# A change to a kernel

A Trainium2 kernel in raw Bass. Each change is traced through the code before it is run; then its result is given, and at the end why.

## The inputs

From the reference program:

~~~python
kernel_name = 'mk_prb_d1_jaxref_r4_c44b06'
~~~

The reference program's inputs, by name, type and shape:

~~~text
L0_attn_x: float32 [2, 2048, 256]
L0_attn_W_Q: float32 [16, 64, 256]
L0_attn_b_Q: float32 [16, 64]
L0_attn_W_K: float32 [16, 64, 256]
L0_attn_b_K: float32 [16, 64]
L0_attn_W_V: float32 [16, 64, 256]
L0_attn_b_V: float32 [16, 64]
L0_attn_W_O: float32 [16, 256, 64]
L0_attn_b_O: float32 [256]
L0_ffn_router_weight: float32 [32, 256]
L0_ffn_e_score_correction_bias: float32 [32]
L0_ffn_gate_up_proj: float32 [32, 256, 256]
L0_ffn_down_proj: float32 [32, 256, 128]
L0_ffn_shared_gate: float32 [512, 256]
L0_ffn_shared_up: float32 [512, 256]
L0_ffn_shared_down: float32 [256, 512]
~~~

## The kernel

This version passes the check below. Parts that the changes do not touch are left out, as marked.

~~~python
from contextlib import ExitStack
import concourse.bass as bass
from concourse import mybir
F32 = mybir.dt.float32
F32R = mybir.dt.float32r
BF16 = mybir.dt.bfloat16
U32 = mybir.dt.uint32
ALU = mybir.AluOpType
ACT = mybir.ActivationFunctionType
AX = mybir.AxisListType
P = 128
B, T, D = 2, 2048, 256
TOK = B * T
NT = TOK // P
DK = D // P
H, DH = 16, 64
E, K = 32, 8
I, SI = 128, 512
CAP = 512
LIMIT, SCALE, EPS = 7.0, 2.5, 1e-5
CH = 512
NC = TOK // CH
TPC = CH // P
NS = T // P
SLOTS = E * CAP
def wait_pos(eng, sem, value):
    if not isinstance(value, int) or value > 0:
        eng.wait_ge(sem, value)
def wait_apart(eng, sem, value, passed):
    if isinstance(value, int):
        wait_pos(eng, sem, value)
    else:
        eng.wait_ge(sem, value)
        eng.sem_inc(passed, 1)
class Memory:
    def __init__(self, nc, stack, tag):
        self.nc, self.stack, self.tag = nc, stack, tag
    def sb(self, name, shape, dt=F32):
        return self.stack.enter_context(self.nc.sbuf_tensor(f"{self.tag}_{name}", shape, dt))
    def ps(self, name, shape, dt=F32):
        return self.stack.enter_context(self.nc.psum_tensor(f"{self.tag}_{name}", shape, dt))
    def sem(self, name):
        return self.stack.enter_context(self.nc.semaphore(f"{self.tag}_{name}"))
    def sems(self, name, n):
        return [self.sem(f"{name}{i}") for i in range(n)]
def project_and_route(nc, io, scr, keep):
    with ExitStack() as stack:
# ... lines 48 to 77 left out
        top = m.sb("top", [P, NT, K])
# ... lines 79 to 90 left out
        base = key[:, :, :].rearrange("p t e -> p (t e)").rearrange("p (t d) -> p t d", d=D)
# ... lines 92 to 110 left out
        staged = m.sem("staged")
        scattered = m.sems("scattered", 2)
        qk_ready = m.sem("qk_ready")
        qk_hi = m.sem("qk_hi")
        qk_lo = m.sem("qk_lo")
        qk_stored = m.sems("qk_stored", 4)
        v_ready = m.sem("v_ready")
        v_summed = m.sem("v_summed")
        v_hi = m.sem("v_hi")
        v_lo = m.sem("v_lo")
        v_stored = m.sems("v_stored", 2)
        gu_ready = m.sem("gu_ready")
        silu_done = m.sem("silu_done")
# ... lines 124 to 126 left out
        base_stored = m.sem("base_stored")
        sp_waits, pool_waits = m.sem("sp_waits"), m.sem("pool_waits")
        block = stack.enter_context(nc.Block())
        XG = NT // 4
        ZR = SLOTS // P // 4
        N_WEIGHTS = 12
        def qk_units(c):
            for u in range(H):
                yield c * H + u, u, u % 2, u // 2
        @block.sync
        def _(sp):
            for g in range(4):
                sp.dma_start(x_sb[:, g * XG:(g + 1) * XG, :],
                             io["x"][g * XG * P:(g + 1) * XG * P, :].rearrange("(t p) d -> p t d", p=P)
                             ).then_inc(x_loaded[g], 16)
            for dst, src in ((wr, io["wr"]), (wq, io["wq"]), (wk, io["wk"]), (wv, io["wv"]), (wg, io["wg"]),
                             (wu, io["wu"]), (wd, io["wd"])):
                sp.dma_start(dst[:, :, :], src).then_inc(weights_loaded, 16)
            sp.dma_start(bq[:, :], io["bq"]).then_inc(weights_loaded, 16)
            sp.dma_start(bk[:, :], io["bk"]).then_inc(weights_loaded, 16)
            sp.dma_start(bv[:, :], io["bv"].partition_broadcast(P)).then_inc(weights_loaded, 16)
            sp.dma_start(bo[:, :], io["bo"].partition_broadcast(P)).then_inc(weights_loaded, 16)
            sp.dma_start(eb[:, :], io["eb"].partition_broadcast(P)).then_inc(weights_loaded, 16)
            sp.wait_ge(zero_made, 1)
            for g in range(ZR):
                sp.dma_start(scr["xbuf"].rearrange("(g p r) d -> g p (r d)", p=P, r=4)[g], zeros[:, :]
                             ).then_inc(zero_stored, 16)
            sp.dma_start(scr["ye"][SLOTS:SLOTS + P, :], zeros[:, 0:D]).then_inc(zero_stored, 16)
            def store_qk(c):
                for n, u, is_key, pair in qk_units(c):
                    dst = scr["k" if is_key else "q"]
                    wait_apart(sp, qk_lo, n + 1, sp_waits)
                    for part, src in ((0, part_hi), (1, part_lo)):
                        sp.dma_start(dst[part, pair * P:(pair + 1) * P, bass.ds(c * CH, CH)],
                                     src[:, u % 4, :].bitcast(F32)).then_inc(qk_stored[u % 4], 16)
            with sp.Fori(0, NC) as c:
                store_qk(c)
            for t in range(NT):
                for half in range(2):
                    n = 2 * t + half
                    wait_apart(sp, v_lo, n + 1, sp_waits)
                    sp.dma_start(scr["v"][half * 8:half * 8 + 8, :, t, :].rearrange("h p c -> p h c"),
                                 v_parts[:, half, :, :, :].rearrange("p h a c -> p h (a c)").bitcast(F32)
                                 ).then_inc(v_stored[half], 16)
            with sp.Fori(0, NC) as c:
                wait_apart(sp, base_done, c + 1, sp_waits)
                sp.dma_start(scr["base"][:, bass.ds(c * TPC, TPC), :], base[:, :, :]).then_inc(base_stored, 16)
            for n in range(4):
                sp.wait_ge(qk_stored[n], NC * H // 4 * 32)
            for half in range(2):
                sp.wait_ge(v_stored[half], NT * 16)
            sp.wait_ge(base_stored, NC * 16)
            sp.wait_ge(zero_stored, (ZR + 1) * 16)
        @block.gpsimd
        def _(pool):
            ident, n = keep["ident"], 0
            nc.gpsimd.memset(ident[:, :], 0.0)
            nc.gpsimd.memset(earlier[:, :], 1.0)
            nc.gpsimd.memset(onesb[:, :], 1.0)
            nc.gpsimd.memset(minus_half[:, :], -0.5).then_inc(pool_step, 1)
            pool.wait_ge(pool_step, 1)
            nc.gpsimd.affine_select(out=ident[:, :], in_=ident[:, :], compare_op=ALU.not_equal, fill=1.0,
                                    base=0, pattern=[[-1, P]], channel_multiplier=1)
            nc.gpsimd.affine_select(out=earlier[:, :], in_=earlier[:, :], compare_op=ALU.is_gt, fill=0.0,
                                    base=0, pattern=[[1, P]], channel_multiplier=-1)
            nc.gpsimd.iota(ebase[:, :, :], pattern=[[0, NT], [CAP, E]], base=1, channel_multiplier=0,
                           allow_small_or_imprecise_dtypes=True).then_inc(consts_made, 1)
            for g in range(4):
                tiles = slice(g * XG, (g + 1) * XG)
                wait_apart(pool, moments_done, g + 1, pool_waits)
                nc.gpsimd.tensor_scalar(veps[:, tiles], moments[:, tiles, 1], EPS, None, ALU.add
                                        ).then_inc(pool_step, 1)
                wait_apart(pool, pool_step, g + 2, pool_waits)
                nc.gpsimd.tensor_tensor(rstd[:, tiles], veps[:, tiles], minus_half[:, tiles], ALU.pow
                                        ).then_inc(rstd_done, 1)
            pool.wait_ge(index_done, 1)
            pool.wait_ge(zero_stored, (ZR + 1) * 16)
            def scatter(i):
                for q in range(2):
                    wait_apart(pool, scattered[q], i * (K * 16), pool_waits)
                    nc.gpsimd.tensor_copy(stage_i[:, q, :], keep["index"][:, bass.ds(2 * i + q, 1), :]
                                          .rearrange("p a k -> p (a k)"))
                    nc.gpsimd.tensor_copy(stage_x[:, q, :], xn[:, bass.ds(2 * i + q, 1), :]
                                          .rearrange("p a d -> p (a d)")).then_inc(staged, 1)
                    wait_apart(pool, staged, 2 * i + q + 1, pool_waits)
                    for k in range(K):
                        nc.gpsimd.indirect_dma_start(
                            out=scr["xbuf"][:, :],
                            out_offset=bass.IndirectOffsetOnAxis(ap=stage_i[:, q, k:k + 1], axis=0),
                            in_=stage_x[:, q, :], in_offset=None,
                            bounds_check=SLOTS - 1, oob_is_err=False).then_inc(scattered[q], 16)
            scatter(0)
            with pool.Fori(1, NT // 2) as i:
                scatter(i)
            for q in range(2):
                pool.wait_ge(scattered[q], NT // 2 * K * 16)
        @block.scalar
        def _(act):
            for n in range(2 * NC):
                act.wait_ge(xt_ready, n + 1)
                nc.scalar.copy(xnT[:, n % 2, (n // 2) * CH:(n // 2 + 1) * CH], ps[:, n % 4, :]
                               ).then_inc(xnT_done, 1)
            for half in range(2):
                act.wait_ge(logits_done, half + 1)
                nc.scalar.activation(score[:, half * 16:half * 16 + 16, :],
                                     ps[:, 4 + half, :].rearrange("p (t e) -> p t e", e=E), ACT.Sigmoid
                                     ).then_inc(score_done, 1)
            def qk_high(c):
                for n, u, is_key, pair in qk_units(c):
                    bias = (bk if is_key else bq)[:, pair:pair + 1]
                    act.wait_ge(qk_ready, n + 1)
                    wait_pos(act, qk_stored[u % 4], (c * 4 + u // 4) * 32)
                    nc.scalar.activation(part_hi[:, u % 4, :], ps[:, 4 + u % 4, :], ACT.Identity, bias=bias
                                         ).then_inc(qk_hi, 1)
            qk_high(0)
            with act.Fori(1, NC) as c:
                qk_high(c)
            for n in range(2 * NT):
                act.wait_ge(v_summed, n + 1)
                wait_pos(act, v_stored[n % 2], (n // 2) * 16)
                nc.scalar.copy(v_parts[:, n % 2, :, 0, :],
                               v_sum[:, n % 2, :].rearrange("p (h c) -> p h c", c=DH)).then_inc(v_hi, 1)
            with act.Fori(0, NC) as c:
                for u in range(4):
                    act.wait_ge(gu_ready, c * 4 + u + 1)
                    nc.scalar.activation(silu_g[:, u % 2, :], ps[:, 2 * (u % 2), :], ACT.Silu
                                         ).then_inc(silu_done, 1)
        @block.vector
        def _(dve):
# ... lines 256 to 274 left out
            def link(ins):
                steps[0] += 1
                ins.then_inc(route_step, 1)
                dve.wait_ge(route_step, steps[0])
            dve.wait_ge(score_done, 2)
            dve.wait_ge(weights_loaded, N_WEIGHTS * 16)
            link(nc.vector.tensor_tensor(key[:, :, :], score[:, :, :],
                                         eb[:, :].unsqueeze(1).to_broadcast([P, NT, E]), ALU.add))
            for t in range(NT):
                last = nc.vector.max(top[:, t, :], key[:, t, :])
# ... lines 285 to 291 left out
            link(nc.vector.tensor_tensor(weight[:, :, :], score[:, :, :], mask[:, :, :], ALU.mult))
            link(nc.vector.tensor_reduce(wsum[:, :], weight[:, :, :], AX.X, ALU.add))
            link(nc.vector.tensor_scalar(wsum[:, :], wsum[:, :], 1e-20, None, ALU.add))
            link(nc.vector.reciprocal(wsum[:, :], wsum[:, :]))
            link(nc.vector.tensor_tensor(weight[:, :, :], weight[:, :, :],
# ... lines 297 to 303 left out
            for s in (1, 2, 4, 8, 16):
                nc.vector.tensor_copy(b[:, 0:s, :], a[:, 0:s, :])
                link(nc.vector.tensor_tensor(b[:, s:NT, :], a[:, s:NT, :], a[:, 0:NT - s, :], ALU.add))
                a, b = b, a
            link(nc.vector.tensor_tensor(b[:, :, :], counts, a[:, :, :], ALU.subtract))
# ... lines 309 to 312 left out
            dve.wait_ge(consts_made, 1)
            link(nc.vector.tensor_tensor(a[:, :, :], a[:, :, :], ebase[:, :, :], ALU.add))
            link(nc.vector.tensor_tensor(key[:, :, :], a[:, :, :], b[:, :, :], ALU.mult))
            for t in range(NT):
                last = nc.vector.max(top[:, t, :], key[:, t, :])
            link(last)
            rows = ta[:, 0:K, :].rearrange("p k e -> p (k e)")
            flat = top[:, :, :].rearrange("p t k -> p (t k)")
            link(nc.vector.tensor_scalar(rows, flat, 0.0, float(SLOTS + 1), ALU.is_equal, ALU.mult))
            nc.vector.scalar_tensor_tensor(out=keep["index"][:, :, :].rearrange("p t k -> p (t k)"), in0=rows,
                                           scalar=-1.0, in1=flat, op0=ALU.add, op1=ALU.add
                                           ).then_inc(index_done, 1)
            dve.wait_ge(index_done, 1)
            for k in range(K):
                link(nc.vector.tensor_tensor(ta[:, :, :], key[:, :, :],
                                             top[:, :, k:k + 1].to_broadcast([P, NT, E]), ALU.is_equal))
                link(nc.vector.tensor_tensor(tb[:, :, :], ta[:, :, :], weight[:, :, :], ALU.mult))
                nc.vector.tensor_reduce(keep["gain"][:, :, k:k + 1], tb[:, :, :], AX.X, ALU.add)
            link(nc.vector.tensor_tensor(x_sb[:, :, :], x_sb[:, :, :],
                                         bo[:, :].unsqueeze(1).to_broadcast([P, NT, D]), ALU.add))
            def qk_low(c):
                for n, u, is_key, pair in qk_units(c):
                    bias = (bk if is_key else bq)[:, pair:pair + 1]
                    dve.wait_ge(qk_hi, n + 1)
                    nc.vector.scalar_tensor_tensor(out=part_lo[:, u % 4, :], in0=ps[:, 4 + u % 4, :], scalar=bias,
                                                   in1=part_hi[:, u % 4, :].bitcast(F32), op0=ALU.add,
                                                   op1=ALU.subtract).then_inc(qk_lo, 1)
            with dve.Fori(0, NC) as c:
                qk_low(c)
            def v_low(n):
                dve.wait_ge(v_hi, n + 1)
                nc.vector.tensor_tensor(v_parts[:, n % 2, :, 1, :],
                                        v_sum[:, n % 2, :].rearrange("p (h c) -> p h c", c=DH),
                                        v_parts[:, n % 2, :, 0, :].bitcast(F32), ALU.subtract).then_inc(v_lo, 1)
            for n in range(2 * NT):
                dve.wait_ge(v_ready, n + 1)
                wait_pos(dve, v_lo, n - 1)
                nc.vector.tensor_tensor(v_sum[:, n % 2, :], ps[:, n % 4, :],
                                        bv[:, (n % 2) * 512:(n % 2 + 1) * 512], ALU.add).then_inc(v_summed, 1)
                if n:
                    v_low(n - 1)
            v_low(2 * NT - 1)
            def shared(c):
# ... lines 356 to 363 left out
                for h in range(2):
                    last = nc.vector.tensor_tensor(base[:, 2 * h:2 * h + 2, :],
                                                   ps[:, 4 + h, :].rearrange("p (t d) -> p t d", d=D),
                                                   x_sb[:, bass.ds(c * TPC + 2 * h, 2), :], ALU.add)
                last.then_inc(base_done, 1)
            shared(0)
# ... lines 370 to 372 left out
        def _(pe):
            def logits(c):
                pe.wait_ge(xnT_done, 2 * c + 2)
                for t in range(c * TPC, (c + 1) * TPC):
                    out = ps[:, 4 + t // 16, (t % 16) * E:(t % 16 + 1) * E]
                    for k in range(DK):
                        last = nc.tensor.matmul(out, xnT[:, k, t * P:(t + 1) * P], wr[:, k, :],
                                                start=(k == 0), stop=(k == DK - 1))
                    if t % 16 == 15:
                        last.then_inc(logits_done, 1)
# ... lines 383 to 403 left out
            def qk(c):
                for n, u, is_key, pair in qk_units(c):
                    w = wk if is_key else wq
                    wait_pos(pe, qk_lo, n - 3)
                    for k in range(DK):
                        last = nc.tensor.matmul(ps[:, 4 + u % 4, :], w[:, k, pair * P:(pair + 1) * P],
                                                xnT[:, k, bass.ds(c * CH, CH)],
                                                start=(k == 0), stop=(k == DK - 1))
                    last.then_inc(qk_ready, 1)
# ... lines 413 to 446 left out
def run_experts(nc, io, scr, keep):
    with ExitStack() as stack:
        m = Memory(nc, stack, "ex")
        ps = m.ps("ps", [P, 8, CH])
        CT = CAP // P
# ... lines 452 to 460 left out
        ye = m.sb("ye", [P, 2, CT, D])
        loaded = m.sems("loaded", 2)
        turned = m.sem("turned")
        xeT_done = m.sem("xeT_done")
# ... lines 465 to 471 left out
        ye_done = m.sem("ye_done")
        stored = m.sems("stored", 2)
        sp_waits, pool_waits = m.sem("sp_waits"), m.sem("pool_waits")
        block = stack.enter_context(nc.Block())
        @block.sync
        def _(sp):
            def load(i):
                for q in range(2):
                    e = 2 * i + q
                    wait_apart(sp, turned, 2 * i + q - 1, sp_waits)
                    wait_apart(sp, gu_ready, 2 * i + q - 1, sp_waits)
                    wait_apart(sp, dn_kept, 2 * i + q - 1, sp_waits)
                    sp.dma_start(xe[:, q, :, :], scr["xbuf"][bass.ds(e * CAP, CAP), :]
                                 .rearrange("(t p) d -> p t d", p=P)).then_inc(loaded[q], 16)
                    sp.dma_start(gu[:, q, :, :], io["gu"][bass.ds(e, 1), :, :, :]
                                 .rearrange("a p k o -> p (a k) o")).then_inc(loaded[q], 16)
                    sp.dma_start(dn[:, q, :], io["dn"][bass.ds(e, 1), :, :]
                                 .rearrange("a p d -> p (a d)")).then_inc(loaded[q], 16)
            load(0)
            with sp.Fori(1, E // 2) as i:
                load(i)
        @block.gpsimd
        def _(pool):
            def store(i):
                for q in range(2):
                    e = 2 * i + q
                    wait_apart(pool, ye_done, 2 * i + q + 1, pool_waits)
                    pool.dma_start(scr["ye"][bass.ds(e * CAP, CAP), :].rearrange("(t p) d -> p t d", p=P),
                                   ye[:, q, :, :]).then_inc(stored[q], 16)
            with pool.Fori(0, E // 2) as i:
                store(i)
            for q in range(2):
                pool.wait_ge(stored[q], E // 2 * 16)
        @block.scalar
        def _(act):
            def turn(i, q):
                n = 2 * i + q
                act.wait_ge(turned, n + 1)
                nc.scalar.copy(xeT[:, q, :, :], ps[:, 2 * q:2 * q + 2, :]).then_inc(xeT_done, 1)
            def down(i, q):
                n = 2 * i + q
                act.wait_ge(down_ready, n + 1)
                wait_pos(act, stored[q], i * 16)
                nc.scalar.copy(ye[:, q, :, :].rearrange("p t d -> p (t d)"),
                               ps[:, 2 * q:2 * q + 2, :].rearrange("p b c -> p (b c)")).then_inc(ye_done, 1)
            def silu(i, q):
                n = 2 * i + q
                act.wait_ge(gate_done, n + 1)
                nc.scalar.activation(silu_g[:, q, :], gate[:, q, :], ACT.Silu).then_inc(silu_done, 1)
            for q in range(2):
                turn(0, q)
                silu(0, q)
            def both(i):
                for q in range(2):
                    turn(i, q)
                    down(i - 1, q)
                    silu(i, q)
            both(1)
            with act.Fori(2, E // 2) as i:
                both(i)
            for q in range(2):
                down(E // 2 - 1, q)
        @block.vector
        def _(dve):
            def hidden(i):
                for q in range(2):
                    n = 2 * i + q
                    dve.wait_ge(gu_ready, n + 1)
                    wait_pos(dve, down_ready, n - 1)
                    nc.vector.tensor_copy(dn_old[:, q, :], dn[:, q, :]).then_inc(dn_kept, 1)
                    nc.vector.tensor_scalar(gate[:, q, :], ps[:, 4 + 2 * q, :], LIMIT, None, ALU.min
                                            ).then_inc(gate_done, 1)
                    nc.vector.tensor_scalar(up[:, q, :], ps[:, 5 + 2 * q, :], LIMIT, -LIMIT, ALU.min, ALU.max
                                            ).then_inc(up_done, 1)
                    dve.wait_ge(up_done, n + 1)
                    dve.wait_ge(silu_done, n + 1)
                    nc.vector.tensor_tensor(hid[:, q, :], silu_g[:, q, :], up[:, q, :], ALU.mult
                                            ).then_inc(hid_done, 1)
            hidden(0)
            with dve.Fori(1, E // 2) as i:
                hidden(i)
        @block.tensor
        def _(pe):
            def turn(i, q):
                pe.wait_ge(loaded[q], i * 48 + 48)
                wait_pos(pe, ye_done, 2 * i + q - 3)
                for k in range(DK):
                    for t in range(CT):
                        last = nc.tensor.transpose(ps[:, 2 * q + k, t * P:(t + 1) * P],
                                                   xe[:, q, t, k * P:(k + 1) * P], keep["ident"][:, :])
                last.then_inc(turned, 1)
            def gate_up(i, q):
                n = 2 * i + q
                pe.wait_ge(xeT_done, n + 1)
                wait_pos(pe, up_done, n - 1)
                for side in range(2):
                    for k in range(DK):
                        last = nc.tensor.matmul(ps[:, 4 + 2 * q + side, :], gu[:, q, k, side * I:(side + 1) * I],
                                                xeT[:, q, k, :], start=(k == 0), stop=(k == DK - 1))
                last.then_inc(gu_ready, 1)
            def down(i, q):
                n = 2 * i + q
                pe.wait_ge(hid_done, n + 1)
                pe.wait_ge(dn_kept, n + 1)
                for t in range(CT):
                    last = nc.tensor.matmul(ps[:, 2 * q + t // 2, (t % 2) * D:(t % 2 + 1) * D],
                                            hid[:, q, t * P:(t + 1) * P], dn_old[:, q, :], start=True, stop=True)
                last.then_inc(down_ready, 1)
            for q in range(2):
                turn(0, q)
                gate_up(0, q)
            def both(i):
                for q in range(2):
                    turn(i, q)
                    pe.wait_ge(xeT_done, 2 * i + q + 1)
                    down(i - 1, q)
                    gate_up(i, q)
            both(1)
            with pe.Fori(2, E // 2) as i:
                both(i)
            for q in range(2):
                down(E // 2 - 1, q)
GT = 4
TILES = T // P
GROUPS = TILES // GT
PV_LAG = GT + 1
OUT_LAG = 2 * GT + 1
LAST = OUT_LAG + TILES
BANK = (4, 5, 7, 7)
FREED = (4, 4, 3, 1)
OUT_BANK = 4
BACK = (1, 1, 1, 2)
def attend(nc, io, scr, keep):
    with ExitStack() as stack:
        m = Memory(nc, stack, "at")
        ps = m.ps("ps", [P, 8, CH])
        q_hh = m.sb("q_hh", [P, 2, CH], F32R)
        q_ll = m.sb("q_ll", [P, 2, CH], F32R)
        k_hl = m.sb("k_hl", [P, 2, T], F32R)
        v_hl = m.sb("v_hl", [P, NS, P], F32R)
        wo = m.sb("wo", [P, 2, D])
        prob = m.sb("prob", [P, 2, T])
        pT_hi = m.sb("pT_hi", [P, 2, NS, CH], F32R)
        pT_lo = m.sb("pT_lo", [P, 2, NS, CH], F32R)
        oT = m.sb("oT", [P, 2, CH])
        acc = m.sb("acc", [P, TILES, D])
        half_max = m.sb("half_max", [P, 2, 2])
        neg_max = m.sb("neg_max", [P, 2])
        half_sum = m.sb("half_sum", [P, TILES, 2])
        total = m.sb("total", [P, TILES])
        inv = m.sb("inv", [P, TILES])
        g_index = m.sb("g_index", [P, K], U32)
        g_gain = m.sb("g_gain", [P, K])
        rows = m.sb("rows", [P, 4, D])
        rest = m.sb("rest", [P, D])
        rest_t = m.sb("rest_t", [P, D])
        q_loaded = m.sems("q_loaded", 2)
        k_loaded = m.sems("k_loaded", 2)
        v_loaded = m.sems("v_loaded", GT)
        wo_loaded = m.sems("wo_loaded", 2)
        scored = m.sem("scored")
        max_step = m.sem("max_step")
        max_done = m.sem("max_done")
        exp_done = m.sem("exp_done")
        turned = m.sem("turned")
        high_done = m.sem("high_done")
        low_done = m.sem("low_done")
        pv_done = m.sem("pv_done")
        oT_done = m.sem("oT_done")
        sum_step = m.sem("sum_step")
        inv_done = m.sem("inv_done")
        projected = m.sem("projected")
        cleared = m.sem("cleared")
        added = m.sem("added")
        rest_loaded = m.sem("rest_loaded")
        finished = m.sem("finished")
        stored = m.sem("stored")
        g_staged = m.sem("g_staged")
        g_base = m.sem("g_base")
        gathered = m.sem("gathered")
        g_step = m.sem("g_step")
        g_stored = m.sem("g_stored")
        sp_waits, pool_waits = m.sem("sp_waits"), m.sem("pool_waits")
        block = stack.enter_context(nc.Block())
        def slots(b, h):
            head = b * H + h
            whole = isinstance(h, int)
            for s in range(LAST if whole and h == H - 1 else TILES):
                tile = head * TILES + s
                back = [(s - 1) // GT, (s - PV_LAG) // GT, (s - OUT_LAG) // GT]
                turn = not (whole and h == 0) or s >= 1
                late = not (whole and h == 0) or s >= 2
                pv = not (whole and h == 0) or s >= PV_LAG
                out = not (whole and h == 0) or s >= OUT_LAG
                yield dict(
                    s=s, head=head, tile=tile, scores=s < TILES, turn=turn and s <= TILES,
                    late=late and s <= TILES + 1,
                    pv=(head * GROUPS + back[1], back[1] % 2, (s - PV_LAG) % GT)
                    if pv and s < PV_LAG + TILES else None,
                    out=(head * GROUPS + back[2], back[2] % GROUPS, (s - OUT_LAG) % GT, s < OUT_LAG)
                    if out and s < OUT_LAG + TILES else None)
        def over_heads(eng, body):
            for b in range(B):
                for s in slots(b, 0):
                    body(b, 0, s)
                with eng.Fori(1, H - 1) as h:
                    for s in slots(b, h):
                        body(b, h, s)
                for s in slots(b, H - 1):
                    body(b, H - 1, s)
        @block.sync
        def _(sp):
            def load_q(b, h, g):
                group = (b * H + h) * GROUPS + g
                wait_apart(sp, scored, 2 * GT * (group - 1), sp_waits)
                for part, dst in ((0, q_hh), (1, q_ll)):
                    src = scr["q"][part, bass.ds(h * DH, DH), b * T + g * CH:b * T + (g + 1) * CH]
                    for rows_ in (slice(0, DH), slice(DH, P)):
                        sp.dma_start(dst[rows_, g % 2, :].bitcast(F32), src).then_inc(q_loaded[g % 2], 16)
            def load_k(b, h, side):
                head = b * H + h
                wait_apart(sp, scored, 2 * ((head - 1) * TILES + (side + 1) * TILES // 2), sp_waits)
                for part in range(2):
                    sp.dma_start(k_hl[part * DH:(part + 1) * DH, side, :].bitcast(F32),
                                 scr["k"][part, bass.ds(h * DH, DH), b * T:(b + 1) * T]).then_inc(k_loaded[side], 16)
            def load_v(b, h, quarter):
                wait_apart(sp, pv_done, GT * ((b * H + h) * GROUPS - 1) + quarter + 1, sp_waits)
                tiles = slice(quarter * GT, (quarter + 1) * GT)
                sp.dma_start(v_hl[:, tiles, :].bitcast(F32),
                             scr["v"][bass.ds(h, 1), :, b * NS + quarter * GT:b * NS + (quarter + 1) * GT, :]
                             .rearrange("a p t c -> p (a t) c")).then_inc(v_loaded[quarter], 16)
            def load_wo(b, h, side):
                wait_apart(sp, projected, (b * H + h) * TILES - TILES // 2 * (1 - side), sp_waits)
                sp.dma_start(wo[:, side, :], io["wo"][bass.ds(h, 1), :, :].rearrange("a p d -> p (a d)")
                             ).then_inc(wo_loaded[side], 16)
            def head_loads(b, h, following):
                load_q(b, h, 1)
                load_k(b, h, 1)
                load_wo(b, h, 0)
                for quarter in range(GT):
                    load_v(b, h, quarter)
                load_q(b, h, 2)
                load_q(b, h, 3)
                load_wo(b, h, 1)
                if following is not None:
                    load_k(*following, 0)
                    load_q(*following, 0)
            def finish_batch(b):
                for t in range(TILES):
                    n = b * TILES + t
                    wait_apart(sp, finished, n, sp_waits)
                    wait_apart(sp, g_stored, 16 * (n + 1), sp_waits)
                    sp.dma_start(rest_t[:, :], scr["rest"][:, n, :]).then_inc(rest_loaded, 16)
                    wait_apart(sp, finished, n + 1, sp_waits)
                    sp.dma_start(io["out"][n * P:(n + 1) * P, :], acc[:, t, :]).then_inc(stored, 16)
            load_k(0, 0, 0)
            load_q(0, 0, 0)
            for b in range(B):
                head_loads(b, 0, (b, 1))
                with sp.Fori(1, H - 1) as h:
                    head_loads(b, h, (b, h + 1))
                head_loads(b, H - 1, (b + 1, 0) if b + 1 < B else None)
                finish_batch(b)
            sp.wait_ge(stored, B * TILES * 16)
        @block.gpsimd
        def _(pool):
            def gather(n, k):
                nc.gpsimd.indirect_dma_start(
                    out=rows[:, k % 4, :], out_offset=None, in_=scr["ye"][:, :],
                    in_offset=bass.IndirectOffsetOnAxis(ap=g_index[:, k:k + 1], axis=0),
                    bounds_check=SLOTS, oob_is_err=True).then_inc(gathered, 16)
            with pool.Fori(0, NT) as n:
                nc.gpsimd.tensor_copy(g_index[:, :], keep["index"][:, bass.ds(n, 1), :]
                                      .rearrange("p a k -> p (a k)"))
                nc.gpsimd.tensor_copy(g_gain[:, :], keep["gain"][:, bass.ds(n, 1), :]
                                      .rearrange("p a k -> p (a k)")).then_inc(g_staged, 1)
                pool.dma_start(rest[:, :], scr["base"][:, bass.ds(n, 1), :].rearrange("p a d -> p (a d)")
                               ).then_inc(g_base, 16)
                wait_apart(pool, g_staged, n + 1, pool_waits)
                for r in range(2):
                    for k in range(4 * r, 4 * r + 4):
                        gather(n, k)
                    if r == 0:
                        wait_apart(pool, g_base, n * 16 + 16, pool_waits)
                    wait_apart(pool, gathered, n * (K * 16) + (r + 1) * 64, pool_waits)
                    for k in range(4):
                        nc.gpsimd.tensor_scalar(rows[:, k, :], rows[:, k, :], g_gain[:, 4 * r + k:4 * r + k + 1],
                                                None, ALU.mult).then_inc(g_step, 1)
                        wait_apart(pool, g_step, n * (2 * K) + 8 * r + 2 * k + 1, pool_waits)
                        nc.gpsimd.tensor_tensor(rest[:, :], rest[:, :], rows[:, k, :], ALU.add).then_inc(g_step, 1)
                        wait_apart(pool, g_step, n * (2 * K) + 8 * r + 2 * k + 2, pool_waits)
                pool.dma_start(scr["rest"][:, bass.ds(n, 1), :].rearrange("p a d -> p (a d)"), rest[:, :]
                               ).then_inc(g_stored, 16)
                wait_apart(pool, g_stored, n * 16 + 16, pool_waits)
        @block.tensor
        def _(pe):
            def transpose(s, unit):
                n = (s["tile"] - BACK[unit]) * GT + unit
                if unit % 2 == 0:
                    pe.wait_ge(exp_done, 2 * s["tile"] - 1 + unit // 2)
                wait_pos(pe, low_done, n + 1 - FREED[unit])
                if BANK[unit] == OUT_BANK and s["out"]:
                    wait_pos(pe, added, s["out"][0] * GT + s["out"][2])
                for j in range(GT):
                    t = unit * GT + j
                    last = nc.tensor.transpose(ps[:, BANK[unit], j * P:(j + 1) * P],
                                               prob[:, (s["s"] - BACK[unit]) % 2, t * P:(t + 1) * P], keep["ident"][:, :])
                last.then_inc(turned, 1)
            def score(s, half):
                i, head = s["s"], s["head"]
                g, j, side = i // GT, i % GT, i // (TILES // 2)
                if half == 0 and j == 0:
                    pe.wait_ge(q_loaded[g % 2], 64 * (head * 2 + g // 2) + 64)
                if half == 0 and i % (TILES // 2) == 0:
                    pe.wait_ge(k_loaded[side], 32 * head + 32)
                wait_pos(pe, exp_done, 2 * s["tile"] - 1 + half)
                for c in (2 * half, 2 * half + 1):
                    for q, first in ((q_hh, True), (q_ll, False)):
                        last = nc.tensor.matmul(ps[:, c, :], q[:, g % 2, j * P:(j + 1) * P],
                                                k_hl[:, side, c * CH:(c + 1) * CH],
                                                start=first, stop=not first)
                last.then_inc(scored, 1)
            def times_v(s, first, last_):
                group, parity, quarter = s["pv"]
                if first == 0:
                    pe.wait_ge(low_done, group * (GT * GT) + (GT - 1) * GT + quarter + 1)
                    pe.wait_ge(v_loaded[quarter],
                               16 * (s["head"] + (1 if s["s"] >= PV_LAG and s["s"] < TILES + PV_LAG else 0)))
                    if quarter == 0:
                        wait_pos(pe, oT_done, group)
                for t in range(quarter * GT + first, quarter * GT + last_):
                    for part in (pT_hi, pT_lo):
                        last = nc.tensor.matmul(ps[:, 6, :], v_hl[:, t, :], part[:, parity, t, :],
                                                start=(t == 0 and part is pT_hi),
                                                stop=(t == NS - 1 and part is pT_lo))
                if last_ == GT:
                    last.then_inc(pv_done, 1)
            def project(s):
                group, g, j, behind = s["out"]
                n = group * GT + j
                if j == 0:
                    pe.wait_ge(oT_done, group + 1)
                    pe.wait_ge(wo_loaded[g // 2], 16 * (s["head"] + (0 if behind else 1)))
                wait_pos(pe, added, n)
                if s["turn"]:
                    pe.wait_ge(low_done, (s["tile"] - 1) * GT + 1)
                nc.tensor.matmul(ps[:, OUT_BANK, 0:D], oT[:, g % 2, j * P:(j + 1) * P], wo[:, g // 2, :],
                                 start=True, stop=True).then_inc(projected, 1)
            def body(b, h, s):
                if s["scores"]:
                    score(s, 0)
                if s["late"]:
                    transpose(s, 3)
                if s["turn"]:
                    transpose(s, 0)
                if s["scores"]:
                    score(s, 1)
                if s["turn"]:
                    transpose(s, 1)
                    transpose(s, 2)
                if s["pv"]:
                    times_v(s, 0, GT)
                if s["out"]:
                    project(s)
            over_heads(pe, body)
        @block.scalar
        def _(act):
            def high(s, unit):
                i = s["s"] - BACK[unit]
                n = (s["tile"] - BACK[unit]) * GT + unit
                act.wait_ge(turned, n + 1)
                nc.scalar.copy(pT_hi[:, i // GT % 2, unit * GT:(unit + 1) * GT, i % GT * P:(i % GT + 1) * P],
                               ps[:, BANK[unit], :].rearrange("p (t c) -> p t c", c=P)).then_inc(high_done, 1)
            def exponent(s, half):
                i, tile = s["s"], s["tile"]
                if half == 0:
                    act.wait_ge(max_done, tile + 1)
                wait_pos(act, turned, GT * (tile - 2) + 2 * half + 2)
                nc.scalar.activation(prob[:, i % 2, half * 1024:(half + 1) * 1024],
                                     ps[:, 2 * half:2 * half + 2, :].rearrange("p b c -> p (b c)"),
                                     ACT.Exp, bias=neg_max[:, i % 2:i % 2 + 1], scale=DH ** -0.5,
                                     accum_out=half_sum[:, i % TILES, half:half + 1]).then_inc(exp_done, 1)
            def body(b, h, s):
                if s["late"]:
                    high(s, 3)
                if s["turn"]:
                    for unit in range(3):
                        high(s, unit)
                if s["scores"]:
                    exponent(s, 0)
                    exponent(s, 1)
                if s["pv"] and s["pv"][2] == GT - 1:
                    group, parity, _ = s["pv"]
                    act.wait_ge(pv_done, GT * (group + 1))
                    wait_pos(act, projected, GT * (group - 1))
                    nc.scalar.copy(oT[:, parity, :], ps[:, 6, :]).then_inc(oT_done, 1)
            over_heads(act, body)
        @block.vector
        def _(dve):
            def low(s, unit):
                i = s["s"] - BACK[unit]
                n = (s["tile"] - BACK[unit]) * GT + unit
                dve.wait_ge(high_done, n + 1)
                where = (slice(None), i // GT % 2, slice(unit * GT, (unit + 1) * GT), slice(i % GT * P, (i % GT + 1) * P))
                nc.vector.tensor_tensor(pT_lo[where], ps[:, BANK[unit], :].rearrange("p (t c) -> p t c", c=P),
                                        pT_hi[where].bitcast(F32), ALU.subtract).then_inc(low_done, 1)
            def maximum(s, half):
                i, tile = s["s"], s["tile"]
                dve.wait_ge(scored, 2 * tile + half + 1)
                nc.vector.tensor_reduce(half_max[:, i % 2, half:half + 1], ps[:, 2 * half:2 * half + 2, :],
                                        AX.XY, ALU.max).then_inc(max_step, 1)
                if half == 1:
                    dve.wait_ge(max_step, 2 * tile + 2)
                    wait_pos(dve, exp_done, 2 * (tile - 1))
                    nc.vector.tensor_scalar(neg_max[:, i % 2:i % 2 + 1], half_max[:, i % 2, 0:1],
                                            half_max[:, i % 2, 1:2], -(DH ** -0.5), ALU.max, ALU.mult
                                            ).then_inc(max_done, 1)
            def body(b, h, s):
                i, tile, head = s["s"], s["tile"], s["head"]
                first = isinstance(h, int) and h == 0
                if first and i == 0:
                    wait_pos(dve, stored, 16 * b * TILES)
                    nc.vector.memset(acc[:, :, :], 0.0).then_inc(cleared, 1)
                if s["scores"]:
                    maximum(s, 0)
                if s["late"]:
                    low(s, 3)
                if s["scores"]:
                    maximum(s, 1)
                if s["turn"]:
                    for unit in range(3):
                        low(s, unit)
                if s["out"]:
                    group, g, j, behind = s["out"]
                    n, t = group * GT + j, g * GT + j
                    dve.wait_ge(projected, n + 1)
                    if j == 0:
                        dve.wait_ge(inv_done, group + 1)
                    if first and i == OUT_LAG:
                        dve.wait_ge(cleared, b + 1)
                    wait_pos(dve, added, n - TILES // 2 + 1)
                    nc.vector.scalar_tensor_tensor(out=acc[:, t, :], in0=ps[:, OUT_BANK, 0:D], scalar=inv[:, t:t + 1],
                                                   in1=acc[:, t, :], op0=ALU.mult, op1=ALU.add
                                                   ).then_inc(added, 1)
                if s["pv"] and s["pv"][2] == 0:
                    group = s["pv"][0]
                    g = (s["s"] - PV_LAG) // GT % GROUPS
                    tiles = slice(g * GT, (g + 1) * GT)
                    dve.wait_ge(exp_done, 2 * GT * (group + 1))
                    nc.vector.tensor_tensor(total[:, tiles], half_sum[:, tiles, 0], half_sum[:, tiles, 1], ALU.add
                                            ).then_inc(sum_step, 1)
                    dve.wait_ge(sum_step, group + 1)
                    nc.vector.reciprocal(inv[:, tiles], total[:, tiles]).then_inc(inv_done, 1)
                if isinstance(h, int) and h == H - 1 and i == LAST - 1:
                    dve.wait_ge(added, (b + 1) * H * TILES)
                    for t in range(TILES):
                        n = b * TILES + t
                        dve.wait_ge(rest_loaded, 16 * (n + 1))
                        nc.vector.tensor_tensor(acc[:, t, :], acc[:, t, :], rest_t[:, :], ALU.add
                                                ).then_inc(finished, 1)
            over_heads(dve, body)
def build(nc, io):
    scr = {
        "xbuf": nc.dram_tensor("xbuf", (SLOTS, D), F32, kind="Internal").ap(),
        "ye": nc.dram_tensor("ye", (SLOTS + P, D), F32, kind="Internal").ap(),
        "q": nc.dram_tensor("q_parts", (2, H * DH, TOK), F32, kind="Internal").ap(),
        "k": nc.dram_tensor("k_parts", (2, H * DH, TOK), F32, kind="Internal").ap(),
        "v": nc.dram_tensor("v_parts", (H, P, NT, P), F32, kind="Internal").ap(),
        "base": nc.dram_tensor("base", (P, NT, D), F32, kind="Internal").ap(),
        "rest": nc.dram_tensor("rest", (P, NT, D), F32, kind="Internal").ap(),
    }
    with ExitStack() as stack:
        m = Memory(nc, stack, "keep")
        keep = {
            "ident": m.sb("ident", [P, P]),
            "index": m.sb("index", [P, NT, K], U32),
            "gain": m.sb("gain", [P, NT, K]),
        }
        project_and_route(nc, io, scr, keep)
        run_experts(nc, io, scr, keep)
        attend(nc, io, scr, keep)
def kernel(**inputs):
    import numpy as np
    import concourse.bacc as bacc
    from concourse.bass_utils import run_bass_kernel_spmd
    a = {n: np.asarray(v) for n, v in inputs.items()}
    def halves(w):
        return w.T.reshape(DK, P, -1).transpose(1, 0, 2)
    wo = a["L0_attn_W_O"].transpose(0, 2, 1)
    gu = a["L0_ffn_gate_up_proj"].transpose(0, 2, 1).reshape(E, DK, P, 2 * I)
    laid = {
        "x": a["L0_attn_x"].reshape(TOK, D),
        "wq": halves(a["L0_attn_W_Q"].reshape(H * DH, D)),
# ... lines 965 to 979 left out
    nc = bacc.Bacc("TRN2", target_bir_lowering=False, num_devices=1)
    arrays, io = {}, {}
    for name, v in laid.items():
        v = np.ascontiguousarray(v)
        arrays[f"in_{name}"] = v
        io[name] = nc.dram_tensor(f"in_{name}", v.shape, mybir.dt.from_np(v.dtype), kind="ExternalInput").ap()
    io["out"] = nc.dram_tensor("out", (TOK, D), F32, kind="ExternalOutput").ap()
    build(nc, io)
    r = run_bass_kernel_spmd(nc, [arrays], core_ids=[0])
    return r.results[0]["out"].reshape(B, T, D)
~~~

## The check

Each version is built for the chip and then run in the instruction-level simulator with its race detector on. The run must end, and the outputs must be finite and agree with the reference within bounds. A version can fail by a data race, a semaphore race, a deadlock, NaN or inf, wrong values, a read of memory that it has not written, or a refusal by the build. The simulator fills memory that was never written with NaN and refuses most reads of bytes that still belong to an earlier tile.

## Change 1, to the kernel above

~~~diff
--- before.py
+++ after.py
@@ -624,7 +624,7 @@
         g_gain = m.sb("g_gain", [P, K])
         rows = m.sb("rows", [P, 4, D])
         rest = m.sb("rest", [P, D])
-        rest_t = m.sb("rest_t", [P, D])
+        rest_t = rows[:, 0:2, :]
         q_loaded = m.sems("q_loaded", 2)
         k_loaded = m.sems("k_loaded", 2)
         v_loaded = m.sems("v_loaded", GT)
@@ -643,9 +643,11 @@
         projected = m.sem("projected")
         cleared = m.sem("cleared")
         added = m.sem("added")
-        rest_loaded = m.sem("rest_loaded")
+        rest_loaded = m.sems("rest_loaded", 2)
         finished = m.sem("finished")
         stored = m.sem("stored")
+        restarted = m.sem("restarted")
+        out_stored = m.sem("out_stored")
         g_staged = m.sem("g_staged")
         g_base = m.sem("g_base")
         gathered = m.sem("gathered")
@@ -655,14 +657,14 @@
         block = stack.enter_context(nc.Block())
         def slots(b, h):
             head = b * H + h
-            whole = isinstance(h, int)
-            for s in range(LAST if whole and h == H - 1 else TILES):
+            opens = b == 0 and isinstance(h, int) and h == 0
+            for s in range(LAST if b == B - 1 and isinstance(h, int) and h == H - 1 else TILES):
                 tile = head * TILES + s
                 back = [(s - 1) // GT, (s - PV_LAG) // GT, (s - OUT_LAG) // GT]
-                turn = not (whole and h == 0) or s >= 1
-                late = not (whole and h == 0) or s >= 2
-                pv = not (whole and h == 0) or s >= PV_LAG
-                out = not (whole and h == 0) or s >= OUT_LAG
+                turn = not opens or s >= 1
+                late = not opens or s >= 2
+                pv = not opens or s >= PV_LAG
+                out = not opens or s >= OUT_LAG
                 yield dict(
                     s=s, head=head, tile=tile, scores=s < TILES, turn=turn and s <= TILES,
                     late=late and s <= TILES + 1,
@@ -716,14 +718,6 @@
                 if following is not None:
                     load_k(*following, 0)
                     load_q(*following, 0)
-            def finish_batch(b):
-                for t in range(TILES):
-                    n = b * TILES + t
-                    wait_apart(sp, finished, n, sp_waits)
-                    wait_apart(sp, g_stored, 16 * (n + 1), sp_waits)
-                    sp.dma_start(rest_t[:, :], scr["rest"][:, n, :]).then_inc(rest_loaded, 16)
-                    wait_apart(sp, finished, n + 1, sp_waits)
-                    sp.dma_start(io["out"][n * P:(n + 1) * P, :], acc[:, t, :]).then_inc(stored, 16)
             load_k(0, 0, 0)
             load_q(0, 0, 0)
             for b in range(B):
@@ -731,8 +725,11 @@
                 with sp.Fori(1, H - 1) as h:
                     head_loads(b, h, (b, h + 1))
                 head_loads(b, H - 1, (b + 1, 0) if b + 1 < B else None)
-                finish_batch(b)
-            sp.wait_ge(stored, B * TILES * 16)
+            for t in range(TILES):
+                sp.wait_ge(added, (B * H - 1) * TILES + t + 1)
+                sp.dma_start(io["out"][(NT - TILES + t) * P:(NT - TILES + t + 1) * P, :], acc[:, t, :]
+                             ).then_inc(out_stored, 16)
+            sp.wait_ge(out_stored, TILES * 16)
         @block.gpsimd
         def _(pool):
             def gather(n, k):
@@ -763,6 +760,15 @@
                 pool.dma_start(scr["rest"][:, bass.ds(n, 1), :].rearrange("p a d -> p (a d)"), rest[:, :]
                                ).then_inc(g_stored, 16)
                 wait_apart(pool, g_stored, n * 16 + 16, pool_waits)
+            for t in range(2):
+                pool.dma_start(rest_t[:, t, :], scr["rest"][:, t, :]).then_inc(rest_loaded[t], 16)
+            for t in range(TILES):
+                pool.wait_ge(finished, t + 1)
+                pool.dma_start(io["out"][t * P:(t + 1) * P, :], acc[:, t, :]).then_inc(stored, 16)
+                if t + 2 < TILES:
+                    pool.dma_start(rest_t[:, t % 2, :], scr["rest"][:, t + 2, :]).then_inc(rest_loaded[t % 2], 16)
+                pool.wait_ge(stored, 16 * (t + 1))
+                pool.dma_start(acc[:, t, :], scr["rest"][:, TILES + t, :]).then_inc(restarted, 16)
         @block.tensor
         def _(pe):
             def transpose(s, unit):
@@ -889,8 +895,7 @@
             def body(b, h, s):
                 i, tile, head = s["s"], s["tile"], s["head"]
                 first = isinstance(h, int) and h == 0
-                if first and i == 0:
-                    wait_pos(dve, stored, 16 * b * TILES)
+                if first and b == 0 and i == 0:
                     nc.vector.memset(acc[:, :, :], 0.0).then_inc(cleared, 1)
                 if s["scores"]:
                     maximum(s, 0)
@@ -907,12 +912,19 @@
                     dve.wait_ge(projected, n + 1)
                     if j == 0:
                         dve.wait_ge(inv_done, group + 1)
-                    if first and i == OUT_LAG:
-                        dve.wait_ge(cleared, b + 1)
+                    if first and b == 0 and i == OUT_LAG:
+                        dve.wait_ge(cleared, 1)
+                    if first and b == 1 and i >= OUT_LAG:
+                        dve.wait_ge(restarted, 16 * (t + 1 if i < TILES - 1 else TILES))
                     wait_pos(dve, added, n - TILES // 2 + 1)
                     nc.vector.scalar_tensor_tensor(out=acc[:, t, :], in0=ps[:, OUT_BANK, 0:D], scalar=inv[:, t:t + 1],
                                                    in1=acc[:, t, :], op0=ALU.mult, op1=ALU.add
                                                    ).then_inc(added, 1)
+                    if isinstance(head, int) and (head - behind + 1) == H:
+                        dve.wait_ge(rest_loaded[t % 2], 16 * (t // 2 + 1))
+                        dve.wait_ge(added, n + 1)
+                        nc.vector.tensor_tensor(acc[:, t, :], acc[:, t, :], rest_t[:, t % 2, :], ALU.add
+                                                ).then_inc(finished, 1)
                 if s["pv"] and s["pv"][2] == 0:
                     group = s["pv"][0]
                     g = (s["s"] - PV_LAG) // GT % GROUPS
@@ -922,13 +934,6 @@
                                             ).then_inc(sum_step, 1)
                     dve.wait_ge(sum_step, group + 1)
                     nc.vector.reciprocal(inv[:, tiles], total[:, tiles]).then_inc(inv_done, 1)
-                if isinstance(h, int) and h == H - 1 and i == LAST - 1:
-                    dve.wait_ge(added, (b + 1) * H * TILES)
-                    for t in range(TILES):
-                        n = b * TILES + t
-                        dve.wait_ge(rest_loaded, 16 * (n + 1))
-                        nc.vector.tensor_tensor(acc[:, t, :], acc[:, t, :], rest_t[:, :], ALU.add
-                                                ).then_inc(finished, 1)
             over_heads(dve, body)
 def build(nc, io):
     scr = {
~~~

### Trace

1. Hunks in order.
 - `rest_t` becomes `rows[:, 0:2, :]`.
 - `rest_loaded` becomes two semaphores; `restarted` and `out_stored` are new.
 - `slots`: only b=0, h=0 counts as opening, and only b=1, h=15 runs to `LAST`=25.
 - `finish_batch` is removed; SP stores the second batch's output on `added` and `out_stored`.
 - Pool gets a tail: loads into `rest_t`, stores of `acc` for batch 0, and reloads of `acc` from `scr["rest"]`.
 - DVE: the `stored` wait and second memset go. `restarted` waits and a per-tile rest addition come in. The closing loop goes.

2. Slot arithmetic at the batch seam. Is b=1, h=0, s=0 a legal continuation? head=16, tile=256, back=[-1,-2,-3]. pv=(62,0,3) and out=(61,1,3,True), so n=247, which is 256-9. `transpose` unit 0 reads `prob` slot (0-1)%2=1 and waits exp_done 511, the first half of tile 255. In `high`, i=-1 gives parity 1 and column block 3, matching tile 15 of head 15. `times_v` waits `v_loaded[3]` at 16*16=256, head 15's load. At s=5 pv becomes (64,0,0) with 16*17. These are the values the dynamic heads use, so the pipeline runs on without a gap.

3. SP loads at the seam, with `finish_batch` gone. `load_wo(1,0,0)` waits projected 256-8=248. PE reaches that at s=0 of head 16 (n=247). `load_v(1,0,0)` waits pv_done 253, made at s=1, and the load is needed at s=5. `load_q(1,0,1)` waits scored 8*64=512, all of head 15, and is needed at s=4. At s=0 PE needs the q and k of (1,0), which `head_loads(0,15,(1,0))` issues before the seam. No cycle there.

4. DVE finishing of batch 0. The condition `(head - behind + 1) == H` holds for head 15 at s=9..15 (t=0..6) and for head 16 at s=0..8 (t=7..15). Head 15 with s<9 gives 15 and head 16 with s>=9 gives 17. Inside `Fori`, head is not an int. So `finished` is incremented exactly 16 times, in tile order. The addition waits `added` n+1, so its read of `acc[:, t, :]` follows the accumulate just before it.

5. Who else holds `rows[:, 0:2, :]`? The gathers write it and Pool arithmetic reads it. In the last trip n=31, r=1, k=3 waits g_step 31*16+8+6+2=512, and then g_stored 512. All `gathered` counts were waited before. Pool issues the two `rest_t` loads after these, so the alias is free, and `scr["rest"]` is completely stored. SP's old `g_stored` wait is therefore covered by Pool's own.

6. `rest_loaded`. Load t+2 goes into slot t%2 after `pool.wait_ge(finished, t + 1)`, which follows DVE's read of tile t. DVE waits 16*(t//2+1): 16 at t=0, 64 at t=6, 128 at t=14. Before the next load on one of these semaphores is issued, DVE has consumed the earlier one, so each has one DMA in flight. Closed by the `finished` wait.

7. `stored`. Store t is issued after finished t+1, and `pool.wait_ge(stored, 16 * (t + 1))` comes before the reload overwrites `acc[:, t, :]`. The next store is issued after that wait, so one store is in flight at a time. The overwrite comes after DVE's last access and after the store's read.

8. `restarted`. Pool trip 0 issues reload 0 (+16), then trip 1: wait finished 2, store 1, load 3, wait stored 32, reload 1 (+16). Does anything wait for reload 0 before reload 1 is issued? No line on Pool waits `restarted`. `finished` 2 comes from DVE at head 15, s=10, long before any DVE wait on `restarted`. All 16 `finished` increments occur by head 16, s=8, while the first wait, `16 * (t + 1 ...)` with t=0, is at s=9. So every reload can be issued without any reload's completion having been observed.

9. Values of that wait: s=9 waits 16, s=10 waits 32, up to s=14 at 96, and s=15 waits 256. The last is a total and cannot be mistaken; it also covers t=7..15 in the next head. The first six are intermediate counts on one semaphore shared by several DMAs. If reload 1's increments arrive while reload 0 is still short of some, 16 can be reached by a mixture, and `acc[:, 0, :]` may be read before it has all landed. The Trainium skill's DMA page gives this arithmetic: two in-flight DMAs on one semaphore let a count pass early, and it asks for one semaphore per in-flight slot.

10. Could the `stored` wait between reloads supply the order? Store t+1 is issued after reload t on the same Pool queue, and its full 16 is awaited before reload t+1. The DMA page says a semaphore increment lands only after every earlier write from that SDMA engine, and that SWDGE has all 16 engines post. On silicon that argues reload t has landed when store t+1 completes. The same page, however, gives the completion semaphore of the DMA itself as the ordering an author has, not placement on one queue. An order based on awaited semaphores contains no edge from reload t to reload t+1. How the race detector treats a Pool queue is not shown.

11. The printed semaphores of the passing code do not settle it in favour of the shared count. `x_loaded[g]` and `v_loaded[quarter]` are separate per piece, `loaded[q]` is refilled only after its consumer, and `weights_loaded` is waited in its printed use only as a total. No printed wait uses an intermediate count with several DMAs outstanding. The suspicion stays open as a semaphore race.

12. The rest of DVE. `cleared` is incremented once and waited as 1. In batch 1 `acc` starts from rest instead of zero, so the rest addition is not needed there; the sum is the same up to rounding order. Accumulates for n=256+t follow the restart.

13. SP output. `added` 31*16+t+1 = 497 to 512 marks head 31's accumulate of tile t, the last write of that tile. The rows are (16+t)*P. All 16 DMAs may be in flight, but `out_stored` is waited only at 256, the total. Those stores read disjoint tiles.

14. Shapes and space. `rest_t[:, t, :]` is [P, D], as are the DRAM slices and `acc` tiles. DVE's two SBUF inputs both start at partition 0. SBUF shrinks by `rest_t`'s 1 KiB. PSUM is unchanged.

15. Weighing: the seam, the finishing addition, the alias and the outputs all close. The riskiest access is DVE's read of `acc[:, t, :]` after a reload, guarded by intermediate counts of `restarted` that up to 16 unordered-by-semaphore DMAs increment. The forecast is that the race detector objects to that wait first, as a semaphore race. The doubt is that Pool-queue order with the intervening `stored` waits may be accepted as ordering the reloads, in which case the version would pass.

Verdict before the run: it fails with a semaphore race (chance of passing: 36 in 100).

### Result

The version passed the check.

## Why change 1 passed

A near version was refused by the build:

~~~text
AssertionError: ran out of SBUF while allocating tensor at_rest_t (dt.float32[128, 2, 256]); need 2048B, have 2016B (base=227328, top=229344)
  line 992, in kernel: build(nc, io)
  line 957, in build: attend(nc, io, scr, keep)
  line 627, in attend: rest_t = m.sb("rest_t", [P, 2, D])
  line 39, in sb: return self.stack.enter_context(self.nc.sbuf_tensor(f"{self.tag}_{name}", shape, dt))
~~~

From that version to this one:

~~~diff
--- before.py
+++ after.py
@@ -625,5 +625,5 @@
         rows = m.sb("rows", [P, 4, D])
         rest = m.sb("rest", [P, D])
-        rest_t = m.sb("rest_t", [P, 2, D])
+        rest_t = rows[:, 0:2, :]
         q_loaded = m.sems("q_loaded", 2)
         k_loaded = m.sems("k_loaded", 2)
@@ -916,9 +916,14 @@
                         dve.wait_ge(cleared, 1)
                     if first and b == 1 and i >= OUT_LAG:
-                        dve.wait_ge(restarted, 16 * (t + 1))
+                        dve.wait_ge(restarted, 16 * (t + 1 if i < TILES - 1 else TILES))
                     wait_pos(dve, added, n - TILES // 2 + 1)
                     nc.vector.scalar_tensor_tensor(out=acc[:, t, :], in0=ps[:, OUT_BANK, 0:D], scalar=inv[:, t:t + 1],
                                                    in1=acc[:, t, :], op0=ALU.mult, op1=ALU.add
                                                    ).then_inc(added, 1)
+                    if isinstance(head, int) and (head - behind + 1) == H:
+                        dve.wait_ge(rest_loaded[t % 2], 16 * (t // 2 + 1))
+                        dve.wait_ge(added, n + 1)
+                        nc.vector.tensor_tensor(acc[:, t, :], acc[:, t, :], rest_t[:, t % 2, :], ALU.add
+                                                ).then_inc(finished, 1)
                 if s["pv"] and s["pv"][2] == 0:
                     group = s["pv"][0]
@@ -930,9 +935,4 @@
                     dve.wait_ge(sum_step, group + 1)
                     nc.vector.reciprocal(inv[:, tiles], total[:, tiles]).then_inc(inv_done, 1)
-                    if isinstance(head, int) and (head - behind + 1) == H:
-                        dve.wait_ge(rest_loaded[t % 2], 16 * (t // 2 + 1))
-                        dve.wait_ge(added, n + 1)
-                        nc.vector.tensor_tensor(acc[:, t, :], acc[:, t, :], rest_t[:, t % 2, :], ALU.add
-                                                ).then_inc(finished, 1)
             over_heads(dve, body)
 def build(nc, io):
~~~

The near version stopped while building: `rest_t` at `[P, 2, D]` needs 2048 B per partition, and the message gives 229344 − 227328 = 2016 B left. The old `[P, D]` buffer took 1024 B. The second slot was therefore 32 B too much. Only the `rest_t` line removes that refusal. The other lines of the diff mend faults the message does not report: the finishing block stood under `if s["pv"] and s["pv"][2] == 0:`, where it could cover at most 4 of batch 0's 16 tiles, and no wait on `restarted` covered tiles 7 to 15.

`rest_t = rows[:, 0:2, :]` takes no new space, and its bytes are free by then. Pool's last trip waits `g_step` 512 after the last multiply and add, then `g_stored` 512. Only afterwards does Pool issue the two `rest_t` loads. Later loads follow `pool.wait_ge(finished, t + 1)`.

The other delicate place is `restarted`. Reload t, then store t+1, are issued by Pool, and `pool.wait_ge(stored, 16 * (t + 1))` in the next trip holds back reload t+1. The Trainium skill's DMA page says all 16 engines post on the software path, and that each increment is a strongly ordered write landing after every earlier write from its engine. A full `stored` count thus likely means the preceding reload and its increments have landed, so increments of two reloads do not mix. The pass does not show which ordering the checker used.

On a chip. No chip run of this version is shown, and a pass in the simulator leaves that open.

The trace in hindsight. Step 10 misjudged the weight of its own evidence. It set out the strongly ordered increment, then set it aside with "An order based on awaited semaphores contains no edge from reload t to reload t+1", which holds only if the queue and that write order are left out. With the page's write order the printed code supplies an edge: store t+1 follows reload t on Pool, and its complete 16 is awaited before reload t+1. Each engine's increment for that store follows its reload writes, the `restarted` increment included.

Step 8's "without any reload's completion having been observed" is true only of direct waits on `restarted`; the `stored` wait observes it indirectly. Step 9's mixture of increments therefore does not arise by the page, though its numbers (16 to 96, then 256) are right. Step 15 carried the same weighing into its forecast of a semaphore race, which the pass contradicts.

Step 5 closed the alias correctly. Step 14 counted the 1 KiB saved.

To carry over. When several Pool-issued DMAs share one counted semaphore, look for a later DMA on the same queue and engines, with strongly ordered increments, whose full count is awaited before the next one is issued. When a scratch buffer is moved into another to save space, check that the old user's last waited step precedes the first new write.
